# A change to a kernel

A Trainium2 kernel in Tile for eight cores. Each change is traced through the code before it is run; then its result is given, and at the end why.

## The inputs

From the reference program:

~~~python
kernel_name = 'mk_flamingo_gated_d1_seqx_r2_091c78'
~~~

The reference program's inputs, by name, type and shape, before any split over the cores:

~~~text
x: bfloat16 [16, 256, 512]
ctx_1024: bfloat16 [16, 256, 512]
g_xattn: bfloat16 [1]
g_ffn: bfloat16 [1]
L0_xattn_Wq: bfloat16 [512, 512]
L0_xattn_Wk: bfloat16 [512, 512]
L0_xattn_Wv: bfloat16 [512, 512]
L0_xattn_Wo: bfloat16 [512, 512]
L0_xattn_bo: bfloat16 [512]
L0_ffn_router_w: bfloat16 [512, 8]
L0_ffn_w_gate: bfloat16 [8, 512, 256]
L0_ffn_w_up: bfloat16 [8, 512, 256]
L0_ffn_w_down: bfloat16 [8, 256, 512]
L0_ffn_ws_gate: bfloat16 [512, 512]
L0_ffn_ws_up: bfloat16 [512, 512]
L0_ffn_ws_down: bfloat16 [512, 512]
~~~

## The kernel

This version passes the check below.

~~~python
from concourse import mybir, bass
from concourse.masks import make_identity
BF = mybir.dt.bfloat16
F32 = mybir.dt.float32
AF = mybir.ActivationFunctionType
ALU = mybir.AluOpType
AX = mybir.AxisListType
SCALE = float(1.0 / (32.0 ** 0.5))
NEG = -1.0e30
def input_shard_spec():
    cores = ("core_a", "core_b", "hbm")
    return {"x": (cores, None, None), "ctx_1024": (cores, None, None)}
def kernel(tc, ins, outs):
    nc = tc.nc
    x, ctx, out = ins["x"], ins["ctx_1024"], outs[0]
    from contextlib import ExitStack
    with ExitStack() as st:
        sb = st.enter_context(tc.sbuf_pool(name="sb", bufs=1))
        wk = st.enter_context(tc.sbuf_pool(name="wk", bufs=2))
        ps = st.enter_context(tc.psum_pool(name="ps", bufs=1))
        def bank(dtype=F32, shape=None, tag="m", bufs=2, name="m"):
            return ps.tile(shape or [128, 512], dtype, tag=tag, bufs=bufs, name=name)
        every = []
        PE = mybir.EngineType.PE
        warm = sb.tile([128, 512], BF, name="warm")
        nc.vector.memset(warm[:], 0.0)
        half = sb.tile([128, 4], F32, name="half")
        nc.vector.memset(half[:], -0.5)
        tdum = sb.tile([128, 1], F32, name="tdum")
        nc.scalar.activation(out=tdum[:], in_=half[:, 0:1], func=AF.Exp)
        ident = sb.tile([128, 128], BF, name="ident")
        make_identity(nc, ident[:])
        maskU = sb.tile([128, 2, 128], BF, name="maskU")
        nc.gpsimd.memset(maskU[:], 0.0)
        nc.gpsimd.affine_select(
            out=maskU[:], in_=maskU[:], pattern=[[0, 2], [-1, 128]], compare_op=ALU.is_ge,
            fill=NEG, base=0, channel_multiplier=1,
        )
        xs = sb.tile([128, 4, 512], BF, name="xs")
        cT = [sb.tile([128, 4, 256], BF, name=f"cT{b}") for b in range(2)]
        xv = x.rearrange("b (t p) d -> p (b t) d", p=128)
        wkq = sb.tile([128, 8, 512], BF, name="wkq", tag="big0")
        wvo = sb.tile([128, 8, 512], BF, name="wvo", tag="big1")
        wT = {"k": wkq[:, 0:4, :], "q": wkq[:, 4:8, :], "v": wvo[:, 0:4, :], "o": wvo[:, 4:8, :]}
        wraw = {"q": sb.tile([128, 4, 512], BF, name="wraw", tag="cw0")[:]}
        gx = sb.tile([128, 2], BF, name="gx")
        bo = sb.tile([128, 512], BF, name="bo")
        rw = sb.tile([128, 4, 8], BF, name="rw")
        wsg = sb.tile([128, 4, 512], BF, name="wsg")
        wsu = sb.tile([128, 4, 512], BF, name="wsu")
        wsd = sb.tile([128, 4, 512], BF, name="wsd")
        cflat = ctx.rearrange("b t d -> (b t) d")
        qv = ins["L0_xattn_Wq"].rearrange("(a p) d -> p a d", p=128)
        nc.sync.dma_start_transpose(out=cT[0][:], in_=cflat[0:256, :])
        nc.scalar.dma_start(out=xs[:, 0:2, :], in_=xv[:, 0:2, :])
        nc.sync.dma_start_transpose(out=wT["k"], in_=ins["L0_xattn_Wk"][:, :])
        nc.scalar.dma_start(out=wraw["q"][:, 0:2, :], in_=qv[:, 0:2, :])
        nc.scalar.dma_start(out=wraw["q"][:, 2:4, :], in_=qv[:, 2:4, :])
        nc.sync.dma_start_transpose(out=wT["v"], in_=ins["L0_xattn_Wv"][:, :])
        nc.scalar.dma_start(out=xs[:, 2:4, :], in_=xv[:, 2:4, :])
        nc.sync.dma_start_transpose(out=cT[1][:], in_=cflat[256:512, :])
        nc.sync.dma_start_transpose(out=wT["o"], in_=ins["L0_xattn_Wo"][:, :])
        nc.gpsimd.dma_start(out=gx[:, 0:1], in_=ins["g_xattn"].rearrange("(a o) -> a o", a=1).broadcast_to([128, 1]))
        nc.gpsimd.dma_start(out=gx[:, 1:2], in_=ins["g_ffn"].rearrange("(a o) -> a o", a=1).broadcast_to([128, 1]))
        nc.gpsimd.dma_start(out=rw[:], in_=ins["L0_ffn_router_w"].rearrange("(a p) e -> p a e", p=128))
        nc.gpsimd.dma_start(out=bo[:], in_=ins["L0_xattn_bo"].rearrange("(a o) -> a o", a=1).broadcast_to([128, 512]))
        nc.sync.dma_start(out=wsg[:], in_=ins["L0_ffn_ws_gate"].rearrange("(a p) f -> p a f", p=128))
        nc.sync.dma_start(out=wsu[:], in_=ins["L0_ffn_ws_up"].rearrange("(a p) f -> p a f", p=128))
        wg, wu, wd = [], [], []
        for e in range(8):
            g = sb.tile([128, 4, 256], BF, name=f"wg{e}")
            u = sb.tile([128, 4, 256], BF, name=f"wu{e}")
            nc.sync.dma_start(out=g[:], in_=ins["L0_ffn_w_gate"][e].rearrange("(a p) f -> p a f", p=128))
            nc.sync.dma_start(out=u[:], in_=ins["L0_ffn_w_up"][e].rearrange("(a p) f -> p a f", p=128))
            wg.append(g)
            wu.append(u)
        nc.sync.dma_start(out=wsd[:], in_=ins["L0_ffn_ws_down"].rearrange("(a p) f -> p a f", p=128))
        for e in range(8):
            d = sb.tile([128, 2, 512], BF, name=f"wd{e}")
            nc.sync.dma_start(out=d[:], in_=ins["L0_ffn_w_down"][e].rearrange("(a p) d -> p a d", p=128))
            wd.append(d)
        def evac(out_ap, in_ap, eng):
            if eng == "a":
                nc.scalar.copy(out=out_ap, in_=in_ap)
            else:
                nc.vector.tensor_copy(out=out_ap, in_=in_ap)
        def ln_stats(src, nt, name):
            mv = sb.tile([128, nt, 2], F32, name=f"mv{name}")
            for t in range(nt):
                bs = wk.tile([128, 6], F32, name="bs")
                nc.vector.bn_stats(out=bs[:], in_=src[:, t, :])
                nc.vector.bn_aggr(out=mv[:, t, :], in_=bs[:])
            rs = sb.tile([128, nt], F32, name=f"rs{name}")
            nc.vector.tensor_scalar(out=rs[:], in0=mv[:, :, 1], scalar1=1e-5, scalar2=None, op0=ALU.add)
            nc.gpsimd.tensor_tensor(out=rs[:], in0=rs[:], in1=half[:, 0:nt], op=ALU.pow)
            return mv, rs
        def ln_norm(src, nt, st_, dst):
            mv, rs = st_
            for t in range(nt):
                nc.vector.tensor_scalar(
                    out=dst[:, t, :], in0=src[:, t, :], scalar1=mv[:, t, 0:1], scalar2=rs[:, t : t + 1],
                    op0=ALU.subtract, op1=ALU.mult,
                )
        def transpose_tok(src, dst, eng, tag="m"):
            pt = bank(BF, [128, 4, 256], tag=tag)
            for kd in range(4):
                for t in range(2):
                    nc.tensor.transpose(pt[:, kd, t * 128 : (t + 1) * 128], src[:, t, kd * 128 : (kd + 1) * 128], ident[:])
            for q in range(2):
                evac(dst[q][:], pt[:, 2 * q : 2 * q + 2, :], eng[q])
        def transpose_w(n, half_, tag, eng):
            pt = bank(BF, [128, 4, 256], tag=tag)
            for kd in range(4):
                for o in range(2):
                    nc.tensor.transpose(
                        pt[:, kd, o * 128 : (o + 1) * 128], wraw[n][:, 2 * half_ + o, kd * 128 : (kd + 1) * 128], ident[:]
                    )
            dst = wT[n][:, :, half_ * 256 : (half_ + 1) * 256]
            if eng == "b":
                evac(dst[:, 0:2, :], pt[:, 0:2, :], "v")
                evac(dst[:, 2:4, :], pt[:, 2:4, :], "a")
            else:
                evac(dst, pt[:], eng)
            yield 530
        qT = [sb.tile([128, 4, 256], BF, name=f"qT{b}") for b in range(2)]
        kT = [sb.tile([128, 4, 256], BF, name=f"kT{b}") for b in range(2)]
        xT = [[sb.tile([128, 2, 256], BF, name=f"xT{b}_{q}") for q in range(2)] for b in range(2)]
        vA = [sb.tile([128, 2, 16, 33], BF, name=f"vA{b}") for b in range(2)]
        xn = sb.tile([128, 4, 512], BF, name="xn", tag="cw1")
        for b in range(2):
            nc.gpsimd.memset(vA[b][:, :, :, 32:33], 1.0)
        def proj_T(n, b, hp, eng, tag="m"):
            dst = kT[b] if n == "k" else qT[b]
            p = bank(F32, [128, 2, 256], tag=tag)
            for o2 in range(2):
                og = hp * 2 + o2
                for kd in range(4):
                    nc.tensor.matmul(
                        p[:, o2, :], lhsT=wT[n][:, kd, og * 128 : (og + 1) * 128], rhs=cT[b][:, kd, :] if n == "k" else xT[b][kd // 2][:, kd % 2, :],
                        start=(kd == 0), stop=(kd == 3),
                    )
                if o2 == 0:
                    yield 525
            dv = dst[:, hp * 2 : hp * 2 + 2, :]
            if n == "k":
                evac(dv, p[:], eng)
            elif eng == "a":
                nc.scalar.mul(out=dv, in_=p[:], mul=SCALE)
            else:
                nc.vector.tensor_scalar(out=dv, in0=p[:], scalar1=SCALE, scalar2=None, op0=ALU.mult)
            yield 525
        def proj_v(b, t, eng, tag="m", h0=0, nh=16):
            p = bank(F32, [128, nh * 32], tag=tag)
            for kd in range(4):
                nc.tensor.matmul(
                    p[:], lhsT=cT[b][:, kd, t * 128 : (t + 1) * 128], rhs=wT["v"][:, kd, h0 * 32 : (h0 + nh) * 32],
                    start=(kd == 0), stop=(kd == 3),
                )
                if kd == 1:
                    yield 33 * nh
            evac(vA[b][:, t, h0 : h0 + nh, 0:32], p[:].rearrange("p (h d) -> p h d", h=nh), eng)
            yield 33 * nh
        def run(g):
            for _ in g:
                pass
        ysb = [sb.tile([128, 2, 512], BF, name=f"ysb{b}") for b in range(2)]
        def att_S(u):
            b, og, hf = u["id"]
            rs = (2 * hf, 2 * hf + 1)
            S = ps.tile([128, 2, 512], F32, tag="s", bufs=2, name="s")
            for i, r in enumerate(rs):
                nc.tensor.matmul(
                    S[:, i, :].rearrange("p (a k) -> p a k", a=4)[:, 0:3:2, :], lhsT=ident[:], rhs=maskU[:],
                    start=True, stop=False, skip_group_check=True,
                )
            for i, r in enumerate(rs):
                sl = slice(32 * r, 32 * r + 32)
                nc.tensor.matmul(
                    S[:, i, 0:128], lhsT=qT[b][sl, og, 0:128], rhs=kT[b][sl, og, 0:128],
                    start=False, stop=True, tile_position=(32 * r, 0), skip_group_check=True,
                )
            for i, r in enumerate(rs):
                sl = slice(32 * r, 32 * r + 32)
                nc.tensor.matmul(
                    S[:, i, 128:384], lhsT=qT[b][sl, og, 128:256], rhs=kT[b][sl, og, 0:256],
                    start=False, stop=True, tile_position=(32 * r, 0), skip_group_check=True,
                )
            m0 = wk.tile([128, 2], F32, name="m0", bufs=3)
            m1 = wk.tile([128, 2], F32, name="m1", bufs=3)
            nc.vector.tensor_reduce(out=m0[:], in_=S[:, :, 0:128], axis=AX.X, op=ALU.max, negate=True)
            nc.vector.tensor_reduce(out=m1[:], in_=S[:, :, 128:384], axis=AX.X, op=ALU.max, negate=True)
            E_ = wk.tile([128, 2, 384], BF, name="E_", bufs=3)
            for i in range(2):
                nc.scalar.activation(out=E_[:, i, 0:128], in_=S[:, i, 0:128], func=AF.Exp, bias=m0[:, i : i + 1])
            for i in range(2):
                nc.scalar.activation(out=E_[:, i, 128:384], in_=S[:, i, 128:384], func=AF.Exp, bias=m1[:, i : i + 1])
            u["E"] = E_
        def att_T(u, eng):
            pp = bank(BF, [128, 2, 384], tag="a")
            for i in range(2):
                for k3 in range(3):
                    nc.tensor.transpose(pp[:, i, k3 * 128 : (k3 + 1) * 128], u["E"][:, i, k3 * 128 : (k3 + 1) * 128], ident[:])
            u["P"] = wk.tile([128, 2, 384], BF, name="P", bufs=3)
            evac(u["P"][:], pp[:], eng)
        def att_V(u):
            b, og, hf = u["id"]
            P = u["P"]
            Y = bank(F32, [128, 2, 2, 33], tag="a")
            for i in range(2):
                h = og * 4 + 2 * hf + i
                nc.tensor.matmul(Y[:, 0, i, :], lhsT=P[:, i, 0:128], rhs=vA[b][:, 0, h, :], start=True, stop=True)
                nc.tensor.matmul(Y[:, 1, i, :], lhsT=P[:, i, 128:256], rhs=vA[b][:, 0, h, :], start=True, stop=False)
                nc.tensor.matmul(Y[:, 1, i, :], lhsT=P[:, i, 256:384], rhs=vA[b][:, 1, h, :], start=False, stop=True)
            rc = wk.tile([128, 2, 2, 1], F32, name="rc", bufs=3)
            nc.vector.reciprocal(out=rc[:], in_=Y[:, :, :, 32:33])
            nc.vector.tensor_tensor(
                out=ysb[b][:, :, (og * 4 + 2 * hf) * 32 : (og * 4 + 2 * hf + 2) * 32].rearrange("p a (h d) -> p a h d", h=2),
                in0=Y[:, :, :, 0:32], in1=rc[:].broadcast_to([128, 2, 2, 32]), op=ALU.mult,
            )
        tg = sb.tile([128, 2], F32, name="tg")
        xb = sb.tile([128, 4, 512], F32, name="xb", tag="big2")
        tgbo = sb.tile([128, 512], F32, name="tgbo")
        yT = [[sb.tile([128, 2, 256], BF, name=f"yT{b}_{q}") for q in range(2)] for b in range(2)]
        x2 = [sb.tile([128, 2, 512], F32, name=f"x2_{b}") for b in range(2)]
        x2n = [sb.tile([128, 2, 512], BF, name=f"x2n{b}") for b in range(2)]
        x2T = [[sb.tile([128, 2, 256], BF, name=f"x2T{b}_{q}") for q in range(2)] for b in range(2)]
        wbc = [None, None]
        def post_steps(b):
            keep = {}
            def s0():
                transpose_tok(ysb[b], yT[b], "va", tag="ma"[b])
            def s1(t):
                p = bank(tag="ma"[b])
                for kd in range(4):
                    nc.tensor.matmul(
                        p[:], lhsT=yT[b][kd // 2][:, kd % 2, t * 128 : (t + 1) * 128], rhs=wT["o"][:, kd, :],
                        start=(kd == 0), stop=(kd == 3),
                    )
                nc.vector.scalar_tensor_tensor(
                    out=x2[b][:, t, :], in0=p[:], scalar=tg[:, 0:1], in1=xb[:, 2 * b + t, :], op0=ALU.mult, op1=ALU.add
                )
                if t == 1:
                    keep["ln"] = ln_stats(x2[b], 2, f"f{b}")
            def s1b():
                ln_norm(x2[b], 2, keep["ln"], x2n[b])
            def s2():
                transpose_tok(x2n[b], x2T[b], "va", tag="ma"[b])
            wts = sb.tile([128, 2, 8], BF, name=f"wts{b}")
            def s3():
                lp = bank(F32, [128, 2, 8], tag="a")
                for t in range(2):
                    for kd in range(4):
                        nc.tensor.matmul(
                            lp[:, t, :], lhsT=x2T[b][kd // 2][:, kd % 2, t * 128 : (t + 1) * 128], rhs=rw[:, kd, :],
                            start=(kd == 0), stop=(kd == 3),
                        )
                lg = sb.tile([128, 2, 8], F32, name=f"lg{b}")
                nc.vector.tensor_copy(out=lg[:], in_=lp[:])
                srt = sb.tile([128, 2, 8], F32, name=f"srt{b}")
                ew = sb.tile([128, 2, 8], F32, name=f"ew{b}")
                sm = sb.tile([128, 2], F32, name=f"sm{b}")
                for t in range(2):
                    nc.vector.max(out=srt[:, t, :], in_=lg[:, t, :])
                nm = sb.tile([128, 2], F32, name=f"nm{b}")
                nc.vector.tensor_scalar(out=nm[:], in0=srt[:, :, 0], scalar1=-1.0, scalar2=None, op0=ALU.mult)
                for t in range(2):
                    nc.scalar.activation(
                        out=ew[:, t, :], in_=lg[:, t, :], func=AF.Exp, bias=nm[:, t : t + 1], accum_out=sm[:, t : t + 1]
                    )
                keep.update(lg=lg, srt=srt, ew=ew, sm=sm)
            def s3b():
                lg, srt, ew, sm = keep["lg"], keep["srt"], keep["ew"], keep["sm"]
                rsm = sb.tile([128, 2], F32, name=f"rsm{b}")
                nc.vector.reciprocal(out=rsm[:], in_=sm[:])
                for t in range(2):
                    nc.vector.scalar_tensor_tensor(
                        out=ew[:, t, :], in0=lg[:, t, :], scalar=srt[:, t, 5:6], in1=ew[:, t, :], op0=ALU.is_ge, op1=ALU.mult
                    )
                    nc.vector.tensor_scalar(
                        out=wts[:, t, :], in0=ew[:, t, :], scalar1=rsm[:, t : t + 1], scalar2=None, op0=ALU.mult
                    )
                wbc[b] = sb.tile([128, 8, 256], BF, name=f"wbc{b}", tag=f"cw{b}")
            def s4(ep):
                p = bank(F32, [128, 2, 256], tag="a")
                for e2 in range(2):
                    for t in range(2):
                        nc.tensor.matmul(
                            p[:, e2, t * 128 : (t + 1) * 128],
                            lhsT=wts[:, t, ep * 2 + e2 : ep * 2 + e2 + 1].broadcast_to([128, 128]), rhs=ident[:],
                            start=True, stop=True,
                        )
                evac(wbc[b][:, ep * 2 : ep * 2 + 2, :], p[:], "va"[ep % 2])
            return s0, s1, s1b, s2, s3, s3b, s4
        hs = [sb.tile([128, 20, 256], BF, name=f"hs{b}", tag=f"big{3 + b}") for b in range(2)]
        def glu(b, k, tanh, own, pool_scale):
            wg_, wu_, f0, dst, e = (wsg, wsu, 256 * k, 2 * k, None) if k < 2 else (wg[k - 2], wu[k - 2], 0, 2 * k, k - 2)
            if own:
                g = bank(F32, [128, 2, 256])[:]
                u = bank(F32, [128, 2, 256])[:]
            else:
                gu = ps.tile([128, 2, 2, 256], F32, tag="s", bufs=2, name="s")
                g, u = gu[:, 0], gu[:, 1]
            def mm(w_, o, ft):
                fs = slice(f0 + ft * 128, f0 + (ft + 1) * 128)
                for kd in range(4):
                    nc.tensor.matmul(o[:, ft, :], lhsT=w_[:, kd, fs], rhs=x2T[b][kd // 2][:, kd % 2, :], start=(kd == 0), stop=(kd == 3))
            s = wk.tile([128, 2, 256], BF, name="s_act", bufs=3)
            def act():
                if tanh:
                    th = wk.tile([128, 2, 256], F32, name="th", bufs=2)
                    nc.scalar.activation(out=th[:], in_=g, func=AF.Tanh, scale=0.5)
                    return th
                nc.scalar.activation(out=s[:], in_=g, func=AF.Silu)
            mm(wg_, g, 0)
            yield 525
            mm(wg_, g, 1)
            if own:
                th = act()
            yield 525
            mm(wu_, u, 0)
            yield 525
            mm(wu_, u, 1)
            if not own:
                th = act()
            if tanh:
                nc.vector.scalar_tensor_tensor(out=s[:], in0=th[:], scalar=1.0, in1=g, op0=ALU.add, op1=ALU.mult)
            sc = 0.5
            h = hs[b][:, dst : dst + 2, :] if e is None else wk.tile([128, 2, 256], BF, name="h", bufs=3)[:]
            if tanh:
                nc.vector.scalar_tensor_tensor(out=h, in0=u, scalar=sc, in1=s[:], op0=ALU.mult, op1=ALU.mult)
            else:
                nc.vector.tensor_tensor(out=h, in0=u, in1=s[:], op=ALU.mult)
            if e is not None:
                for ft in range(2):
                    (nc.gpsimd if pool_scale else nc.vector).tensor_tensor(
                        out=hs[b][:, dst + ft, :], in0=h[:, ft, :], in1=wbc[b][:, e, :], op=ALU.mult
                    )
            yield 525
        oc = [sb.tile([128, 512], BF, name=f"oc{i}") for i in range(4)]
        def down(b, t, cols=(0, 512)):
            c0, c1 = cols
            p = bank(F32, [128, c1 - c0])
            ts_ = slice(t * 128, (t + 1) * 128)
            for j in range(20):
                rhs = wsd[:, j, c0:c1] if j < 4 else wd[(j - 4) // 2][:, (j - 4) % 2, c0:c1]
                nc.tensor.matmul(p[:], lhsT=hs[b][:, j, ts_], rhs=rhs, start=(j == 0), stop=(j == 19))
                if j % 2 == 1 and j < 19:
                    yield 525
            nc.vector.scalar_tensor_tensor(
                out=oc[2 * b + t][:, c0:c1], in0=p[:], scalar=tg[:, 1:2], in1=x2[b][:, t, c0:c1], op0=ALU.mult, op1=ALU.add
            )
            yield 525
        def chain(*gs):
            for g in gs:
                yield from g
        def call(f, *a):
            f(*a)
            yield 500
        def pump(g, ns):
            while ns > 0:
                got = next(g, None)
                if got is None:
                    return
                ns -= got
        ET = mybir.EngineType
        mctx = tc.manual_schedule(engines={ET.PE, ET.DVE, ET.Activation, ET.Pool})
        mctx.__enter__()
        wps = bank(tag="a")
        def heat(n):
            for _ in range(n):
                nc.tensor.matmul(wps[:], lhsT=warm[:, 0:128], rhs=warm[:], start=True, stop=True)
        heat(9)
        ln0 = ln_stats(xs[:, 0:2, :], 2, "1a")
        run(transpose_w("q", 0, "m", "a"))
        heat(3)
        ln_norm(xs[:, 0:2, :], 2, ln0, xn[:, 0:2, :])
        run(transpose_w("q", 1, "m", "a"))
        run(proj_T("k", 0, 0, "a"))
        transpose_tok(xn[:, 0:2, :], xT[0], "va", tag="a")
        run(proj_T("k", 0, 1, "a"))
        run(proj_T("q", 0, 0, "v"))
        units = [{"id": (b, og, hf)} for b in range(2) for og in range(4) for hf in range(2)]
        att_S(units[0])
        run(proj_v(0, 0, "a"))
        att_S(units[1])
        run(proj_v(0, 1, "a"))
        fill = chain(
            proj_T("q", 0, 1, "a"), proj_T("k", 1, 0, "a"),
            call(transpose_tok, xn[:, 2:4, :], xT[1], "va"), proj_T("q", 1, 0, "a"),
            proj_v(1, 0, "a"), proj_v(1, 1, "a"),
        )
        fill2 = chain(proj_T("k", 1, 1, "a"), proj_T("q", 1, 1, "a"))
        p0 = post_steps(0)
        p1 = post_steps(1)
        moe0 = chain(*[glu(0, k, k < 7, k < 4, True) for k in range(10)])
        for i in range(17):
            if i < 16:
                att_T(units[i], "v" if i < 8 else "a")
            if i == 1:
                ln_norm(xs[:, 2:4, :], 2, ln1, xn[:, 2:4, :])
            if i + 2 < 16:
                if i + 2 == 8:
                    run(fill)
                if i + 2 == 12:
                    run(fill2)
                att_S(units[i + 2])
            if i < 7:
                pump(fill, 500)
            elif i == 9:
                p0[0]()
                pump(fill2, 1050)
            elif i == 10:
                p0[1](0)
                p0[1](1)
            elif i == 12:
                p0[3]()
            elif i >= 13:
                pump(moe0, 1000)
            if i == 7 or i == 8:
                pump(fill2, 1050)
            if i > 0:
                att_V(units[i - 1])
            if i == 0:
                ln1 = ln_stats(xs[:, 2:4, :], 2, "1b")
                nc.scalar.activation(out=tg[:], in_=gx[:], func=AF.Tanh)
                nc.gpsimd.tensor_scalar(out=tgbo[:], in0=bo[:], scalar1=tg[:, 0:1], scalar2=None, op0=ALU.mult)
                for t in range(4):
                    nc.gpsimd.tensor_tensor(out=xb[:, t, :], in0=xs[:, t, :], in1=tgbo[:], op=ALU.add)
            if i < 7:
                pump(fill, 500)
            elif i == 11:
                p0[2]()
            elif i == 13:
                p0[4]()
            elif i == 14:
                p0[5]()
                pump(moe0, 500)
            elif i >= 15:
                pump(moe0, 1000)
                p0[6](2 * (i - 15))
                p0[6](2 * (i - 15) + 1)
        pump(moe0, 1050)
        p1[0]()
        pump(moe0, 1050)
        p1[1](0)
        p1[1](1)
        pump(moe0, 3150)
        p1[2]()
        pump(moe0, 1050)
        p1[3]()
        pump(moe0, 1050)
        p1[4]()
        pump(moe0, 1050)
        p1[5]()
        pump(moe0, 1050)
        for ep in range(4):
            p1[6](ep)
            pump(moe0, 500)
        run(moe0)
        moe1 = chain(*[glu(1, k, False, False, False) for k in range(10)])
        pump(moe1, 4200)
        run(down(0, 0))
        run(down(0, 1))
        run(moe1)
        run(down(1, 0))
        run(down(1, 1))
        mctx.__exit__(None, None, None)
        ov = out.rearrange("(r b) (t p) d -> b t p r d", b=2, t=2)
        for c in range(4):
            every.append(sb.tile([128, 8, 512], BF, name=f"ev{c}", tag=f"big{c}"))
        for c in range(4):
            with tc.collective(replica_groups=[list(range(8))], shared_outs=[every[c][:]], sems=1) as cc:
                inc = cc.remote_dma_broadcast_einops(
                    every[c][:], oc[c][:], remote_sem=cc.sems[0], repeat="R p f -> S p R f"
                )
                cc.wait_inc(cc.sems[0], inc, acquire=[every[c][:]])
            nc.sync.dma_start(out=ov[c // 2, c % 2], in_=every[c][:])
~~~

## The check

Each version is built for the chip and then run in the instruction-level simulator with its race detector on. The run must end, and the outputs must be finite and agree with the reference within bounds. A version can fail by a data race, a semaphore race, a deadlock, NaN or inf, wrong values, a read of memory that it has not written, or a refusal by the build. The simulator fills memory that was never written with NaN and refuses most reads of bytes that still belong to an earlier tile. Tile gives a tile its slot at its first write; tiles of one tag take their slots in the order in which the code first writes them, while other ready work may be reordered; a deadlock over slots is found when the kernel is built. The race detector takes semaphore waits and drains, with what follows from them, as order. Queue order serves between TensorE's matmuls and transposes, except in the row-tile case below; on another engine it does not order a compute instruction's write after an earlier compute instruction's read, whatever the distance. It also counts as data races, when nothing orders them, two engines on one PSUM bank and 32-partition quadrant, reads included; two matmuls from different row tiles of one tiling mode into one bank and quadrant; and two Pool instructions in which different Q7 cores both read or both write the same 16 partitions, the cores being counted from each operand's start partition. A wait on an engine's compute instruction covers its earlier compute instructions. Most reads of SBUF or PSUM bytes last written under another tensor's name are refused, padding included.

## Change 1, to the kernel above

~~~diff
--- before.py
+++ after.py
@@ -1,4 +1,5 @@
 from concourse import mybir, bass
+from concourse.libnrt import PhysicalAddress, get_dma_mask_from_physical, logical_to_physical_core_id
 from concourse.masks import make_identity
 BF = mybir.dt.bfloat16
 F32 = mybir.dt.float32
@@ -337,6 +338,7 @@
                     )
             yield 525
         oc = [sb.tile([128, 512], BF, name=f"oc{i}") for i in range(4)]
+        every.extend(sb.tile([128, 7, 512], BF, name=f"ev{c}", tag=f"big{c}") for c in range(3))
         def down(b, t, cols=(0, 512)):
             c0, c1 = cols
             p = bank(F32, [128, c1 - c0])
@@ -459,19 +461,43 @@
         run(moe0)
         moe1 = chain(*[glu(1, k, False, False, False) for k in range(10)])
         pump(moe1, 4200)
-        run(down(0, 0))
-        run(down(0, 1))
-        run(moe1)
-        run(down(1, 0))
-        run(down(1, 1))
+        ov = out.rearrange("(r b) (t p) d -> b t p r d", b=2, t=2)
+        every.append(sb.tile([128, 7, 512], BF, name="ev3", tag="ev3"))
+        with tc.collective(replica_groups=[list(range(8))], shared_outs=[e[:] for e in every], sems=4) as cc:
+            def phys(arm, rank):
+                first = arm.logical - arm.logical % 8
+                return logical_to_physical_core_id(first + rank, arm.node_id_4, trn_type="TRN2")
+            def ship(k, pieces):
+                for c, c0, c1 in pieces:
+                    nc.sync.dma_start(out=ov[c // 2, c % 2][:, 0, c0:c1], in_=oc[c][:, c0:c1])
+                dsts = [every[c][:] for c, _, _ in pieces]
+                for arm in tc.SwitchCoreId([ET.Pool], n=256):
+                    rank = arm.logical % 8
+                    root = phys(arm, 0)
+                    if rank == 0:
+                        cc.wait_entry_barrier(synchronizes=dsts)
+                        total = sum(
+                            bin(get_dma_mask_from_physical(phys(arm, r), root)).count("1") for r in range(1, 8)
+                        )
+                        cc.wait_inc(cc.sems[k], total * len(pieces), acquire=dsts)
+                    else:
+                        pa = PhysicalAddress.from_phys(root, node_id=arm.node_id_4)
+                        for c, c0, c1 in pieces:
+                            cc.remote_dma(
+                                every[c][:, rank - 1, c0:c1], oc[c][:, c0:c1], remote_sem=cc.sems[k],
+                                pid=pa.pnc, routing_id=pa.rid,
+                                dma_engine_mask=get_dma_mask_from_physical(int(arm.pa.phys), root),
+                            )
+                for c, c0, c1 in pieces:
+                    nc.sync.dma_start(out=ov[c // 2, c % 2][:, 1:8, c0:c1], in_=every[c][:, :, c0:c1])
+            run(down(0, 0))
+            run(down(0, 1))
+            ship(0, [(0, 0, 512), (1, 0, 512)])
+            run(moe1)
+            run(down(1, 0))
+            ship(1, [(2, 0, 512)])
+            run(down(1, 1, (0, 256)))
+            ship(2, [(3, 0, 256)])
+            run(down(1, 1, (256, 512)))
+            ship(3, [(3, 256, 512)])
         mctx.__exit__(None, None, None)
-        ov = out.rearrange("(r b) (t p) d -> b t p r d", b=2, t=2)
-        for c in range(4):
-            every.append(sb.tile([128, 8, 512], BF, name=f"ev{c}", tag=f"big{c}"))
-        for c in range(4):
-            with tc.collective(replica_groups=[list(range(8))], shared_outs=[every[c][:]], sems=1) as cc:
-                inc = cc.remote_dma_broadcast_einops(
-                    every[c][:], oc[c][:], remote_sem=cc.sems[0], repeat="R p f -> S p R f"
-                )
-                cc.wait_inc(cc.sems[0], inc, acquire=[every[c][:]])
-            nc.sync.dma_start(out=ov[c // 2, c % 2], in_=every[c][:])
~~~

### Trace

**Step 1, the diff in order.**
- Imports: three names for physical core addresses.
- `every.extend(... [128, 7, 512] ... tag=f"big{c}")` for c = 0..2: three tiles of 7168 bytes per partition, in the tags of `wkq`, `wvo` and `xb`. Only `tile()` calls happen here.
- The tail inside the manual schedule: `ov` moves up, and a fourth tile `ev3` gets its own tag. One collective has four semaphores and all four tiles as `shared_outs`. `ship` is new. `down(1, 1)` is split into two column halves.
- The removed tail: four collectives broadcasting eight slots to every core, with four waits and four full stores.

**Step 2, space.** Do 7168 new bytes for `ev3` fit?
- Pool `sb`, small tiles through `rw`: warm 1024, half and tdum 64, ident 256, maskU 512, xs 4096, cT 4096, big0 and big1 16384, cw0 and cw1 8192, gx/bo/rw about 1120. This gives 35744.
- Weights wsg/wsu/wsd 12288 and wg/wu/wd 49152 bring it to 97184.
- Statistics 256, qT and kT 8192, xT 4096, vA 4224, ysb 4096, tg and big2 8224, tgbo 2048, yT 4096, x2 8192, x2n 4096, x2T 4096, router tiles about 640, big3 and big4 20480, oc 4096. Total about 174016.
- Pool `wk`: bs 64, m0 and m1 192, E_ 4608, P 4608, rc 96, s_act 3072, th 4096, h 3072. About 19808.
- With `ev3` the sum is about 200990. The Trainium skill's SBUF page gives about 208 KiB usable, 212992 bytes, so roughly 12000 remain. Space closes.

**Step 3, slots.** Are `big0`..`big2` free when the new tiles take them? The last reads of `wkq` are in `proj_T`, which `run(fill)` and `run(fill2)` finish before the MoE tail. `wT["o"]` and `xb` are last read in `p1[1](0)` and `p1[1](1)`. All of these precede the collective in program order, and no later line writes the old tiles. No slot cycle appears. `big3` keeps only `hs[0]`, so the previous reuse of that slot disappears.

**Step 4, the split projection.** `down(1, 1, (0, 256))` takes `p = bank(F32, [128, 256])`, one bank of tag `m`. It runs 20 matmuls with `start=(j == 0)` and `stop=(j == 19)`, reading `wsd[:, j, 0:256]` for j < 4 and `wd[(j-4)//2]` after. At j = 19 the index is `wd[7][:, 1, 0:256]`, which is in range. The store goes to `oc[3][:, 0:256]`, with `x2` cut by the same columns. The second call covers 256:512. The two together write all 512 columns, and each is read only by its own `ship`.

**Step 5, ship 0 on rank 0.** The pieces are (0, 0, 512) and (1, 0, 512). The core stores its own `oc[0]` and `oc[1]` at index 0 of `ov`. Pool then runs `cc.wait_entry_barrier(synchronizes=dsts)` and `cc.wait_inc(cc.sems[0], total * 2, acquire=dsts)`. `total` sums the bits of seven engine masks, one per sender, and each sender issues two DMAs on its mask. The count matches if each masked engine adds one; the body of `remote_dma` is not printed. Afterwards the sync store reads `every[c][:, :, 0:512]`, slots 0..6, into `ov[..., 1:8]`. Ranks 1..7 fill slots `rank - 1` = 0..6, so all seven are filled. Rank 0 is complete.

**Step 6, semaphore reuse.** k is 0, 1, 2, 3 for the four calls, and each has one waiter on rank 0. The counts are 2, 1, 1 and 1 times `total`. No two calls share a semaphore, so increments of one call cannot satisfy another's wait.

**Step 7, tile 3 shipped in halves.** Ship 2 stores columns 0:256 while senders may already write 256:512 for ship 3. The byte ranges are disjoint, and ship 3 waits on its own semaphore before its store. This closes on `every[c][:, :, c0:c1]`.

**Step 8, ship 0 on rank 3.** Who writes this core's `every[0]`? The arm takes the `else` branch: `pa` is built from `root = phys(arm, 0)`, and both `remote_dma` calls go to core 0, slot 2. No core targets rank 3, because every sender's `pid` and `routing_id` name the root. The `else` branch contains no local write and no wait.

After the switch comes the line

`nc.sync.dma_start(out=ov[c // 2, c % 2][:, 1:8, c0:c1], in_=every[c][:, :, c0:c1])`

It stands in `ship` itself, at the level of `for arm in tc.SwitchCoreId`, not under `if rank == 0`. Rank 3 therefore executes it and reads 7 × 512 elements per partition of `every[0]`.

**Step 9, the contents of those bytes on rank 3.** `every[0]` sits in the `big0` slot, whose bytes on this core were last written by the transposes into `wkq` and by `transpose_w`. They were written under the name `wkq` and not since. `every[1]` has `wvo`'s bytes and `every[2]` has `xb`'s. `ev3` has a fresh tag that nothing writes on ranks 1..7, so it holds whatever lay there, NaN if never used. Could the `shared_outs` declaration count as a write? It stores no data in any printed line; how the builder marks the tiles there is not shown. Under the stated rule, most reads of bytes last written under another tensor's name are refused.

**Step 10, the removed waits.** The earlier tail had `cc.wait_inc(..., acquire=[every[c][:]])` on all eight cores, with a broadcast filling every core's tile. Now only rank 0 receives and acquires, but the store stayed on all cores. Even if the read were let through, ranks 1..7 would put stale weights and unwritten `ev3` bytes into their outputs, with their own rows at index 0. Whether outputs of cores other than 0 are compared is not shown.

**Step 11, remaining places.** Senders issue no explicit entry wait; whether `remote_dma` implies it is in unseen lines. `oc[c]` is written by VectorE and read by the sync store and the remote DMA, both reads after the write, which Tile tracks.

**Step 12, weighing.** The root's path looks complete. The first fault expected is on ranks 1..7: the store in `ship(0, ...)` reads `every[0]`, whose bytes still belong to `wkq`. It holds on every schedule, since no sender ever targets those cores. The read of `ev3` would come later, in ships 2 and 3. The forecast is a refused read; the remaining chance of a pass is that the shared tiles are exempted and only core 0's output is compared.

Verdict before the run: it reads memory that it has not written, or goes out of bounds (chance of passing: 27 in 100).

### Result

The version read memory that it had not written, or went out of bounds.

~~~text
concourse.bass_interp.WorkerFailure: Worker process crashed during simulation: 6 (exit code 1)
Worker 6 raised RuntimeError: Attempt to read data for sbuf tensor ev0_231 (id: 81) accessed memory that's potentially conflicting with
- wkq_122 (line 43, id: 14)
~~~

## Trying a fix

Steps 8 and 9 found this fault. Worker 6, as tensor `ev0_231`, reads bytes still under `wkq_122` (line 43): the store of slots `1:8` in `ship` runs on every core, while only core 0 receives. It belongs in the rank 0 arm, on Pool, the only engine switched.

~~~diff
--- before.py
+++ after.py
@@ -481,4 +481,6 @@
                         )
                         cc.wait_inc(cc.sems[k], total * len(pieces), acquire=dsts)
+                        for c, c0, c1 in pieces:
+                            nc.gpsimd.dma_start(out=ov[c // 2, c % 2][:, 1:8, c0:c1], in_=every[c][:, :, c0:c1])
                     else:
                         pa = PhysicalAddress.from_phys(root, node_id=arm.node_id_4)
@@ -489,6 +491,4 @@
                                 dma_engine_mask=get_dma_mask_from_physical(int(arm.pa.phys), root),
                             )
-                for c, c0, c1 in pieces:
-                    nc.sync.dma_start(out=ov[c // 2, c % 2][:, 1:8, c0:c1], in_=every[c][:, :, c0:c1])
             run(down(0, 0))
             run(down(0, 1))
~~~

Ranks 1 to 7 no longer read `every`, and on rank 0 the store follows `acquire=dsts` in the same arm, so it waits for that arm's count. Two risks remain: the other cores now leave rows `1:8` of `out` unwritten, which fails if their outputs are compared, and the semaphore total may not equal `total * len(pieces)`. Pool may wait inside the arm, but no sender depends on that wait. A pass is somewhat more likely than not. Chance of passing: 60 in 100.

The patched version passed the check.

The run confirms that the read of `every` in the rank 0 arm is covered by its `acquire=dsts`, and that the check accepts ranks 1 to 7 without rows `1:8`; the patched version was not run on a chip. The patch cures the fault. It gives up the sync queue for these stores: they now issue from Pool, whose later work on rank 0 can queue behind their wait. No other printed line reads `every`.

## Why change 1 failed

The deciding rule is the check's, shown by the message: most reads of SBUF or PSUM bytes last written under another tensor's name are refused, and this store's is one. `wait_inc` does not help the cores that only send: a store after the join waits for the largest count of the arms, padded elsewhere, and padding brings no bytes. Before the change, the broadcast filled `every[c]` on every core ahead of the store.

On a chip ranks 1 to 7 would store stale bytes in their own rows 1:8. The passing version never writes those rows there, so harm to a used result is unclear (not run).

The trace in hindsight. The forecast before the run was right, by the right cause: step 8 found the store outside the arms, step 9 the old bytes beneath it. Step 5 is false in "Pool then runs" of `cc.wait_inc`: here, without `block_collective=True`, it executes nothing, and later accesses to the `acquire=` buffers wait. The space total recounts to 200992, agreeing with "about 200990". Step 10's second fault, the stale rows 1:8 on ranks 1 to 7, is gone from the patched version, which still stores row 0 on every core. Steps 5, 9 and 11 left open the bodies of `remote_dma` and `shared_outs`; the message settles that `shared_outs` did not exempt the read.

To carry over. When a broadcast to all cores becomes a gather to one root, check that each read of the receive buffer runs only on cores where those bytes have been written, here by placing it in the root's arm, because code after the switch also runs on cores that received nothing.
